# A change to a kernel

A Trainium2 kernel in raw Bass. Each change is traced through the code before it is run; then its result is given, and at the end why.

## The inputs

From the reference program:

~~~python
kernel_name = 'mk_sandwich_d1_jaxref_r8_c51f67'
~~~

The reference program's inputs, by name, type and shape:

~~~text
L0_attn_hidden_states: float32 [1, 1024, 256]
L0_attn_q_a_w: float32 [192, 256]
L0_attn_q_a_ln_w: float32 [192]
L0_attn_q_b_w: float32 [3072, 192]
L0_attn_kv_a_w: float32 [1088, 256]
L0_attn_kv_a_ln_w: float32 [64]
L0_attn_kv_b_w: float32 [4096, 64]
L0_attn_o_w: float32 [256, 2048]
L0_attn_sp_q_w: float32 [256, 256]
L0_attn_sp_k_w: float32 [256, 256]
L0_attn_sp_v_w: float32 [256, 256]
L0_attn_sp_o_w: float32 [256, 256]
L0_attn_gate_w: float32 [2, 256]
L0_attn_gate_b: float32 [2]
L0_ffn_up_kernel: float32 [256, 1024]
L0_ffn_up_bias: float32 [1024]
L0_ffn_down_kernel: float32 [1024, 256]
L0_ffn_down_bias: float32 [256]
~~~

## The kernel

This version passes the check below. Parts that the changes do not touch are left out, as marked.

~~~python
from contextlib import ExitStack
import numpy as np
import concourse.bass as bass
from concourse import mybir
F32 = mybir.dt.float32
F32R = mybir.dt.float32r
I32 = mybir.dt.int32
ALU = mybir.AluOpType
ACT = mybir.ActivationFunctionType
AX = mybir.AxisListType.X
P = 128
S, HID = 1024, 256
H, NOPE, ROPE, DV = 16, 128, 64, 128
DQ = NOPE + ROPE
QR, LAT = 192, 64
# ... lines 16 to 18 left out
NK = HID // P
NP = H // 2
HALF = 512
# ... lines 22 to 25 left out
def prologue(nc, a, d, g, sem):
    jobs = [("w1T", k) for k in range(NK)] + [("xT", k, 0) for k in range(NK)] + [("spT", 0)]
# ... lines 28 to 32 left out
    index = {j: n for n, j in enumerate(jobs)}
# ... lines 34 to 36 left out
    by_act = [j in act_jobs for j in jobs]
    with ExitStack() as ctx:
        def sb(name, shape, dt=F32):
            return ctx.enter_context(nc.sbuf_tensor(name, shape, dt))
        bank = [ctx.enter_context(nc.psum_tensor(f"a_bank{i}", [P, HALF], F32)) for i in range(8)]
# ... lines 42 to 67 left out
        ident, cpair, gates, xT, wst = g["ident"], g["cpair"], g["gates"], g["ctx67"], g["wst"]
# ... lines 69 to 77 left out
        ev_act = sem("ev_act")
        ev_dve = sem("ev_dve")
# ... lines 80 to 95 left out
        def evacuated(eng, n):
            for s, flag in ((ev_act, True), (ev_dve, False)):
                count = sum(b == flag for b in by_act[:n + 1])
                if count:
                    eng.wait_ge(s, count)
# ... lines 101 to 111 left out
        def sync_program(sp):
# ... lines 113 to 124 left out
            for h in range(2):
                rows = heads[NOPE:DQ].rearrange("d (n two) r -> d n two r", two=2)[:, :, h, :]
                at = slice(64 * h, 64 * h + 64)
                sp.dma_start(wpe[at, :, 0:QR], rows).then_inc(s_wpe, 16)
                sp.dma_start(wpe[at, :, QR:256], rows[:, :, P:QR]).then_inc(s_wpe, 16)
            sp.dma_start(lnq[:, :], a["q_a_ln_w"].rearrange("(a n) -> a n", a=1).broadcast_to((P, QR))).then_inc(s_ln, 16)
            sp.dma_start(lnkv[:, :], a["kv_a_ln_w"].rearrange("(a n) -> a n", a=1).broadcast_to((P, LAT))).then_inc(s_ln, 16)
            sp.dma_start(gate_b[:, :], a["gate_b"].rearrange("(a n) -> a n", a=1).broadcast_to((P, 2))).then_inc(s_ln, 16)
# ... lines 133 to 145 left out
        def pool_program(pool):
            own = [0]
            def link(ins):
                own[0] += 1
                ins.then_inc(pool_own, 1)
# ... lines 151 to 157 left out
            for q in range(2):
# ... lines 159 to 169 left out
                pool.tensor_tensor(g["xl"][:, q, :], xT[:, q, :], g["xh"][:, q, :].bitcast(F32),
                                   ALU.subtract).then_inc(xl_ready, 1)
        def tensor_program(pe):
            def transposes(n, blocks):
                at = 0
                for src in blocks:
                    k, m = src.shape[0], src.shape[1]
                    mm = pe.transpose(bank[n % 8][0:m, at:at + k], src, ident[0:k, 0:k])
                    at += k
                mm.then_inc(pe_job, 1)
# ... lines 180 to 259 left out
        def scalar_program(act):
            for n, job in enumerate(jobs):
                if job[0] in split:
# ... lines 263 to 265 left out
                    act.activation(hi_of(job), bank[n % 8][:, :], ACT.Copy).then_inc(hi_ready, 1)
                elif by_act[n]:
                    act.wait_ge(pe_job, n + 1)
                    act.activation(*plain(n), ACT.Copy).then_inc(ev_act, 1)
# ... lines 270 to 276 left out
                if job in (("proj1", 3), ("proj1", 7)):
                    k = job[1] // 4
                    evacuated(act, index[("xT", k, 1)])
                    act.activation(g["xh"][:, k, :], xT[:, k, :], ACT.Copy).then_inc(xh_ready, 1)
# ... lines 281 to 283 left out
                if job == ("lat1", 0):
                    evacuated(act, n)
                    act.activation(wst[:, 0, 0:6, :].rearrange("p c j -> p (c j)"),
                                   wall[0][:, 0, :, :].rearrange("p c j -> p (c j)"), ACT.Copy).then_inc(w0_hi, 1)
        def vector_program(dve):
            own = [0]
            def link(ins):
                own[0] += 1
                ins.then_inc(dve_own, 1)
# ... lines 293 to 301 left out
            for q in range(2):
                dve.wait_ge(rstd_ready, q + 1)
                for t in range(4 * q, 4 * q + 4):
                    dve.tensor_scalar(xn[:, t, :], xn[:, t, :], mv[:, t, 0:1], rstd[:, t:t + 1],
                                      ALU.subtract, ALU.mult).then_inc(xn_ready, 1)
            def normalise(q):
                dve.wait_ge(rms_ready, q + 1)
                if q == 0:
                    dve.wait_ge(s_ln, 48)
                for t in range(4 * q, 4 * q + 4):
                    dve.scalar_tensor_tensor(cpair[:, t, :, :],
                                             m1[:, t, QR:QR + LAT].unsqueeze(1).broadcast_to((P, 2, LAT)), rms[:, 1, t:t + 1],
                                             lnkv[:, :].unsqueeze(1).broadcast_to((P, 2, LAT)), ALU.mult, ALU.mult)
                for t in range(4 * q, 4 * q + 4):
                    ins = dve.scalar_tensor_tensor(m1[:, t, 0:QR], m1[:, t, 0:QR], rms[:, 0, t:t + 1],
                                                   lnq[:, :], ALU.mult, ALU.mult)
                link(ins)
                four = slice(4 * q, 4 * q + 4)
                dve.tensor_copy(m1[:, four, QR:256], m1[:, four, P:QR]).then_inc(norm_ready, 1)
            for n, job in enumerate(jobs):
                kind = job[0]
                if kind in split:
# ... lines 324 to 326 left out
                    if kind == "qm1T":
                        dve.tensor_tensor(hi[64:P, :], src[64:P, :], hi[64:P, :].bitcast(F32),
                                          ALU.subtract).then_inc(ev_dve, 1)
                    else:
                        lo = (sp_stage(job)[1] if kind == "spqk" else
                              g["kyl" if kind == "cT" else "qm0l"][:, half_of(job[1])])
                        dve.tensor_tensor(lo, src[:, :], hi.bitcast(F32), ALU.subtract).then_inc(ev_dve, 1)
                elif not by_act[n]:
                    dve.wait_ge(pe_job, n + 1)
                    dve.tensor_copy(*plain(n)).then_inc(ev_dve, 1)
                if kind == "proj1" and job[1] % 4 == 3:
# ... lines 338 to 344 left out
                    if q:
# ... lines 346 to 349 left out
                        dve.tensor_tensor(gl[:, :, :], gl[:, :, :], gmax[:, :].unsqueeze(2).broadcast_to((P, NT, 2)),
                                          ALU.subtract).then_inc(logits, 1)
# ... lines 352 to 360 left out
                if job == ("lat1", 0):
                    dve.wait_ge(w0_hi, 1)
                    dve.tensor_tensor(wst[:, 0, 6:12, :].rearrange("p c j -> p (c j)"),
                                      wall[0][:, 0, :, :].rearrange("p c j -> p (c j)"),
                                      wst[:, 0, 0:6, :].rearrange("p c j -> p (c j)").bitcast(F32),
                                      ALU.subtract).then_inc(w0_lo, 1)
        done = {"evacuated": evacuated, "index": index, "last": len(jobs) - 1, "w0_lo": w0_lo, "xh_ready": xh_ready,
# ... lines 368 to 433 left out
def attention(nc, a, d, g, sem, done):
# ... lines 435 to 437 left out
    x_index = {}
# ... lines 439 to 443 left out
    with ExitStack() as ctx:
        def sb(name, shape, dt=F32):
            return ctx.enter_context(nc.sbuf_tensor(name, shape, dt))
        NX = 3
        xb = [ctx.enter_context(nc.psum_tensor(f"xb{i}", [P, 2, HALF], F32)) for i in (1, 2)]
        pvm = ctx.enter_context(nc.psum_tensor("pvm", [P, HALF], F32))
        pvp = ctx.enter_context(nc.psum_tensor("pvp", [P, HALF], F32))
        xb.insert(0, ctx.enter_context(nc.psum_tensor("xb0", [P, 2, HALF], F32)))
# ... lines 452 to 456 left out
        ep = sb("ep", [P, 8, HALF])
        acc = sb("acc", [P, 2, HALF])
        pq = sb("pq", [P, 2, 2, HALF], F32R)
        with nc.sbuf_tensor("pk_f", [P, 2, 2, S], F32) as pk_f:
            pass
        pk = sb("pk", [P, 2, 2, S], F32R)
# ... lines 463 to 465 left out
        mr = sb("mr", [P, S], F32R)
# ... lines 467 to 470 left out
        ctxr = sb("ctxr", [P, HALF])
        sums = sb("sums", [P, HALF])
        pvr = sb("pvr", [P, HALF])
        prec = sb("prec", [P, HALF])
        rs = sb("rs", [P, 2 * HALF // P])
        prs = sb("prs", [P, 4 * HALF // P])
        amax = sb("amax", [P, S // 32])
        inv = sb("inv", [P, S // 32])
        wraw = sb("wraw", [P, 6, P])
        ident, cpair, xT = g["ident"], g["cpair"], g["ctx67"]
        spT = pattern_weights(g)
        SK = [(0, 0, 1), (0, 1, 0), (0, 1, 1), (1, 1, 0), (1, 1, 1)]
        sk_out = [tuple(g[n][:, 1, h * HALF:(h + 1) * HALF] for n in names) for names, h in (
# ... lines 484 to 486 left out
        oT = ep[:, :, :].rearrange("p a b -> p (a b)").rearrange("p (h n) -> p h n", n=HID)
        wv = acc[:, :, :].rearrange("p a b -> p (a b)").rearrange("p (h l) -> p h l", l=LAT)
        spo_nat = [t[:, 0:HID] for t in (ctxr, sums)]
# ... lines 490 to 502 left out
        x_ready = sem("x_ready")
# ... lines 504 to 530 left out
        ctx_ready = sem("ctx_ready")
# ... lines 532 to 548 left out
        ctx_back = sem("ctx_back")
        pat_back = [sem(f"pat_back{i}") for i in range(2)]
        DIRECT = 2 * NP - 2
        PDIRECT = NP - 2
        NSTACK = 12
        QUANTIZE, SIGN = QSTEPS + 2, 15
        NBACK = 4 + 1 + 4 * PDIRECT + DIRECT
        LAST = ORDER[3]
        def x_bank(v, tile):
            return xb[x_index[(v, *tile)] % NX]
        def x_wait(eng, v, tile):
            eng.wait_ge(x_ready, x_index[(v, *tile)] + 1)
        def x_emptied(eng, v, tile):
# ... lines 562 to 565 left out
            n = sum(t[1] not in ("T", "M") and (t[1] in BY_ACT) == kind and i <= x_index[(v, *tile)]
                    for t, i in x_index.items())
# ... lines 568 to 570 left out
        def order_of(v, u):
            return 4 * v + ORDER.index(u)
        def half_of(i):
            return slice(i * HALF, (i + 1) * HALF)
        def weights_at(v, s):
            return v + 1 < NP and s == (9 if v else 13)
        def sync_program(sp):
            def load_stacks(v, parts=(0, 1)):
                quad, b = v // 2, v % 2
                for w in parts:
                    cols = slice(0, S) if w else half_of(v % 2)
# ... lines 582 to 596 left out
            def load_minus_one(b):
                sp.wait_ge(sel_set, 3)
                for j in range(2):
                    row = 64 * j + 3 * PD
                    sp.dma_start(pk[row:row + 1, b, :, :].rearrange("p t (c n) -> p (t c) n", n=P).bitcast(F32),
                                 sel[64 * j:64 * j + 1, :].bitcast(F32).unsqueeze(1).broadcast_to((1, 2 * S // P, P))
# ... lines 603 to 608 left out
            def first_slot():
                sp.wait_ge(done["sp_stored"], 96)
                sp.wait_ge(done["pe_job"], done["index"][("pe1T", 1)] + 1)
# ... lines 612 to 614 left out
                sp.wait_ge(done["w_stored"], 16)
                sp.wait_ge(done["w0_lo"], 1)
                sp.dma_start(o_nat, a["o_w"].rearrange("(m p) n -> p m n", p=P)).then_inc(ow_in, 16)
                sp.wait_ge(done["pe_job"], done["last"] + 1)
                sp.dma_start(wv, a["kv_b_w"].rearrange("(h d) l -> d h l", d=NOPE + DV)[NOPE:NOPE + DV]
                             ).then_inc(ow_in, 16)
                done["store_weights"](sp, 1)
# ... lines 622 to 632 left out
                for q in range(4):
                    sp.dma_start(d["vp"][q].rearrange("p (t n) -> p t n", t=NT),
                                 vf.rearrange("p (t n) -> p t n", n=HID)[:, :, 64 * q:64 * q + 64]).then_inc(vstored, 16)
# ... lines 636 to 666 left out
            def load_late(c):
                rows = a["ffn_down"].rearrange("(k p) n -> p k n", p=P)[:, 4 * (c - 2):4 * (c - 1), :]
                sp.dma_start(late[c - 2].rearrange("p (k n) -> p k n", n=HID), rows).then_inc(late_in[c - 2], 16)
# ... lines 670 to 679 left out
            def gather(n):
                v, i = n // 2 + 1 + n % 2, n % 2
                x_emptied(sp, v, ("S", i))
# ... lines 683 to 685 left out
            def spread(n):
# ... lines 687 to 689 left out
                for h in range(2):
                    sp.dma_start(sums[64 * h:64 * h + 64, :], d["rec"][n, h:h + 1, :].broadcast_to((64, HALF))
# ... lines 692 to 698 left out
            def spread_pattern(it):
                sp.wait_ge(prec_done, it + 1)
                sp.dma_start(d["prec"][it].rearrange("h (p c) -> (h p) c", p=32), prs[:, :]).then_inc(prec_stored, 16)
                if it:
                    sp.wait_ge(pat_ready, it)
                    sp.wait_ge(pat_stored, 16 * min(it, PDIRECT))
                    if it == NP - 1:
                        sp.wait_ge(pat_back[0], 64)
# ... lines 707 to 709 left out
                for hh in range(4):
                    sp.dma_start(prec[32 * hh:32 * hh + 32, :], d["prec"][it, hh:hh + 1, :].broadcast_to((32, HALF))
                                 ).then_inc(prec_in, 16)
            def load_weights_back():
                for j in range(4):
                    sp.dma_start((rot if j < 2 else rc)[:, j % 2, :], d["vo"][j]).then_inc(ctx_back, 16)
                sp.dma_start(g["xh"][:, 0, :].bitcast(F32), d["ffn"]).then_inc(ctx_back, 16)
                load_late(2)
                load_late(3)
            def load_patterns(its):
                for it in its:
                    sp.wait_ge(pat_stored, 16 * (it + 1))
                    for hh in range(4):
                        at = 64 * (it // 2 % 2) + PD * hh
                        sp.dma_start(pattern_tile(g, it // 4, it % 2)[at:at + PD, :],
                                     d["pat"][it, 32 * hh:32 * hh + PD, :]).then_inc(ctx_back, 16)
            def move_pattern(it):
                sp.wait_ge(pat_ready, it + 1)
                for hh in range(4):
                    at = 64 * (it // 2 % 2) + PD * hh
                    sp.dma_start(pattern_tile(g, it // 4, it % 2)[at:at + PD, :],
                                 prec[32 * hh:32 * hh + PD, :]).then_inc(pat_back[it - PDIRECT], 16)
            def load_contexts(pairs):
                for pair in pairs:
                    sp.wait_ge(ctx_stored, 16 * (2 * pair + 2))
                    for half in range(2):
                        sp.dma_start(context_tile(g, pair)[:, half_of(half)], d["ctx"][pair, :, half_of(half)]
                                     ).then_inc(ctx_back, 16)
# ... lines 738 to 741 left out
            for v in slots:
# ... lines 743 to 780 left out
                if 2 <= v <= NP:
                    sp.wait_ge(ctx_ready, 2 * (v - 2) + 2)
                    sp.dma_start(d["ctx"][v - 2, :, HALF:S], ctxr[:, :]).then_inc(ctx_stored, 16)
# ... lines 784 to 799 left out
                if v == NP:
# ... lines 801 to 803 left out
                    done["load_residual"](sp)
                if v == NP + 1:
                    move_pattern(NP - 1)
                    done["load_biases"](sp)
# ... lines 808 to 811 left out
                if 1 <= v < NP:
                    sp.wait_ge(ctx_ready, 2 * (v - 1) + 1)
                    sp.dma_start(d["ctx"][v - 1, :, 0:HALF], ctxr[:, :]).then_inc(ctx_stored, 16)
# ... lines 815 to 818 left out
            sp.wait_ge(ctx_back, 16 * NBACK)
            for s in pat_back:
                sp.wait_ge(s, 64)
        def pool_program(pool):
            pool.wait_ge(done["pe_job"], done["last"] + 1)
            done["evacuated"](pool, done["last"])
            pool.wait_ge(done["s_const"], 32)
# ... lines 826 to 844 left out
            def rope_lo_of(v, u):
# ... lines 846 to 849 left out
                pool.tensor_tensor(lo[:, v % 2, half], rc[:, n % 2, :], hi[:, v % 2, half].bitcast(F32),
                                   ALU.subtract).then_inc(rope_lo, 1)
            def add(it, s):
# ... lines 853 to 857 left out
                if kt == 1:
                    if q == 1:
                        x_wait(pool, it + 1, ("S", 0))
                    elif it >= 1:
                        x_wait(pool, it + 1, ("S", 1))
# ... lines 863 to 879 left out
        def scalar_program(act):
            def produce(v, u):
                tile, n = x_bank(v, ("P", u)), order_of(v, u)
# ... lines 883 to 887 left out
                act.activation(raw[:, n % 2, :], tile[:, 0, :], ACT.Copy).then_inc(raw_ready, 1)
                if u < 2:
                    act.activation(qyh[:, v % 2, half_of(u)], tile[:, 1, :], ACT.Copy).then_inc(lat_hi, 1)
            def x_tile(v, tile):
# ... lines 892 to 898 left out
                elif kind == "sk":
                    if i == 0:
                        act.wait_ge(done["sp_stored"], 96)
                    if i == 4:
                        act.wait_ge(sk_stored[0], 32)
                    act.activation(sk_out[i][0], src[:, 0, :], ACT.Copy).then_inc(sk_hi, 1)
                elif kind == "sv":
                    act.activation(vf[:, half_of(i)], src[:, 0, :], ACT.Copy).then_inc(x_act, 1)
# ... lines 907 to 920 left out
                elif kind == "oT":
                    if i == 0:
                        act.wait_ge(done["w_stored"], 32)
                    to = oT[:, 2 * i:2 * i + 2, :] if i < 8 else g["spoT"][:, :, :]
                    act.activation(to.rearrange("p h n -> p (h n)"), src[:, 0, :], ACT.Copy).then_inc(x_act, 1)
                elif kind == "vo":
                    act.activation(vo_out[i][:, :], src[:, 0, :], ACT.Copy).then_inc(x_act, 1)
                elif kind == "S":
                    n = 2 * (v - 2) + 1 if i else 2 * (v - 1)
                    if n:
                        act.wait_ge(ctx_ready, n)
                    act.activation(sums[:, :], src[:, 0, :], ACT.Copy).then_inc(x_act, 1)
            def rope_hi_of(v, u):
# ... lines 934 to 936 left out
                act.activation(to, rc[:, n % 2, :], ACT.Copy).then_inc(rope_hi, 1)
            for v in slots:
                it = v - 1
                for s in range(NS):
                    if s == 1 and v >= 2 or s == 9 and 1 <= v <= NP:
                        n = 2 * (v - 2) + 1 if s == 1 else 2 * it
                        act.wait_ge(pvm_done, NT * (n + 1))
                        if n:
                            act.wait_ge(ctx_ready, n)
# ... lines 946 to 948 left out
                        act.activation(ctxr[:, :], pvm[:, :], ACT.Copy).then_inc(ctx_out, 1)
                    if s == 2 and v >= 2:
# ... lines 951 to 953 left out
                        act.activation(pvr[:, :], pvp[:, :], ACT.Copy).then_inc(pat_out, 1)
# ... lines 955 to 958 left out
                    if weights_at(v, s):
                        act.wait_ge(wraw_in, 16 * (v + 1))
                        act.activation(wst[:, (v + 1) % 2, 0:6, :].rearrange("p c j -> p (c j)"),
                                       wraw[:, :, :].rearrange("p c j -> p (c j)"), ACT.Copy).then_inc(w_hi, 1)
        def vector_program(dve):
            def produce(v, u):
                tile, n = x_bank(v, ("P", u)), order_of(v, u)
# ... lines 966 to 969 left out
                if n == 0:
                    dve.wait_ge(done["s_const"], 32)
                if u < 2:
                    dve.tensor_tensor(rc[:, n % 2, :], tile[:, 0, :], g["cos"][:, half], ALU.mult).then_inc(cos_done, 1)
                    dve.wait_ge(lat_hi, 2 * v + u + 1)
                    dve.tensor_tensor(qyl[:, v % 2, half], tile[:, 1, :], qyh[:, v % 2, half].bitcast(F32),
                                      ALU.subtract).then_inc(x_dve, 1)
                else:
                    dve.tensor_tensor(rc[:, n % 2, :], tile[:, 0, :], g["cos"][:, half], ALU.mult).then_inc(x_dve, 1)
            def x_tile(v, tile):
# ... lines 980 to 982 left out
                if kind == "sk":
                    hi, lo = sk_out[i]
                    dve.wait_ge(sk_hi, i + 1)
                    dve.tensor_tensor(lo, x_bank(v, tile)[:, 0, :], hi.bitcast(F32), ALU.subtract).then_inc(x_dve, 1)
# ... lines 987 to 1010 left out
            def main_division(n):
# ... lines 1012 to 1017 left out
                dve.tensor_tensor(to, ctxr[:, :], sums[:, :], ALU.mult).then_inc(ctx_ready, 1)
# ... lines 1019 to 1039 left out
            def link(ins):
                links[0] += 1
                ins.then_inc(q_own, 1)
# ... lines 1043 to 1045 left out
            def quantize(c, step):
                spread = lambda t: t[:, :].unsqueeze(2).broadcast_to((P, S // 32, 32))
# ... lines 1048 to 1102 left out
            for v in range(NP + 1):
                for s in range(NS):
# ... lines 1105 to 1107 left out
                    if weights_at(v, s):
                        dve.wait_ge(w_hi, v + 1)
                        dve.tensor_tensor(wst[:, (v + 1) % 2, 6:12, :].rearrange("p c j -> p (c j)"),
                                          wraw[:, :, :].rearrange("p c j -> p (c j)"),
                                          wst[:, (v + 1) % 2, 0:6, :].rearrange("p c j -> p (c j)").bitcast(F32),
                                          ALU.subtract).then_inc(w_lo, 1)
                    for _ in range(quantized_at(v, s)):
                        if q_step < 4 * QSTEPS:
                            quantize(*divmod(q_step, QSTEPS))
                            q_step += 1
            def last_quantized():
                for step in range(q_step, 4 * QSTEPS):
                    quantize(*divmod(step, QSTEPS))
            return {"main_reciprocal": main_reciprocal, "main_division": main_division, "last_quantized": last_quantized,
                    "pattern_reciprocal": pattern_reciprocal, "pattern_division": pattern_division}
        def tensor_program(pe):
# ... lines 1124 to 1127 left out
            def paired(out, pairs, rows):
                for n, (w, x) in enumerate(pairs):
                    for h in range(2):
                        at = slice(64 * h, 64 * h + rows)
                        mm = pe.matmul(out[:, h, :], w[at, :], x[at, :], start=(n == 0), stop=(n == len(pairs) - 1))
                return mm
            def main_scores(it, s, out):
                q, kt, b = s // NT, s % NT, it % 2
                keys, queries = slice(kt * P, (kt + 1) * P), half_of(q)
# ... lines 1137 to 1175 left out
            def x_tile(v, tile):
                kind, i = tile
                n = x_index[(v, *tile)]
# ... lines 1179 to 1181 left out
                else:
                    done["evacuated"](pe, done["last"] - 6 + 2 * n)
# ... lines 1184 to 1187 left out
                elif kind == "P":
                    if i == ORDER[0] and v:
                        pe.wait_ge(w_lo, v)
                    if v == 0:
                        if i == ORDER[0]:
                            pe.wait_ge(done["w0_lo"], 1)
                        if i < 2:
                            done["evacuated"](pe, done["index"][("qm1T", i)])
                        else:
                            pe.wait_ge(done["xh_ready"], 2)
                            pe.wait_ge(done["xl_ready"], 2)
                    hi, lo = ([wst[:, b, 6 * part + c, :] for c in range(6)] for part in range(2))
                    half = half_of(i % 2)
                    if i < 2:
                        qm0h, qm0l, qm1 = g["qm0h"][:, half], g["qm0l"][:, half], g["qm1"][:, half]
                        qm1u = g["qm1u"][:, half]
                        for part, upper in enumerate((qm1, qm1u)):
                            at = slice(64 * part, 64 * part + 64)
# ... lines 1206 to 1211 left out
                    else:
                        pairs = []
                        for k in range(NK):
# ... lines 1215 to 1222 left out
                elif kind == "mm":
# ... lines 1224 to 1228 left out
                    queries, keys = slice(q * HALF + t, (q + 1) * HALF, 4), half_of(kt)
                    mm = paired(out, [(qxh[:, pair % 2, queries], kxh[:, pair % 2, keys]),
                                      (qyh[:, pair % 2, queries], kyh[:, keys])], 64)
                elif kind == "sk":
                    w, m, h = SK[i]
                    mm = passes(out[:, 0, :], [(spT[w][:, k, m * P:(m + 1) * P], xT[:, k, half_of(h)])
                                               for k in range(NK)])
                elif kind == "sv":
                    for j in range(2):
                        t = 2 * i + j
                        mm = passes(out[:, 0, j * HID:(j + 1) * HID],
                                    [(xT[:, k, t * P:(t + 1) * P], spT[2][:, k, :]) for k in range(NK)])
# ... lines 1241 to 1251 left out
                elif kind == "vo":
                    x_emptied(pe, 0, ("oT", 8))
                    for j in range(2):
                        for h in range(2):
                            hd = 2 * (2 * i + j) + h
                            mm = pe.matmul(out[64 * h:64 * h + 64, 0, j * HID:(j + 1) * HID], wv[:, hd, :],
                                           oT[:, hd, :], start=True, stop=True)
                elif kind == "S":
# ... lines 1260 to 1266 left out
                mm.then_inc(x_ready, 1)
# ... lines 1268 to 1274 left out
                        main_values(v - 1, s - 1)
                    if s == 1 and v >= 2:
                        pattern_values(v - 2, NT - 1)
                    if s >= 3 and s % 2 and 1 <= v <= NP:
                        pattern_values(v - 1, (s - 3) // 2)
    last_in = [max((i, t) for t, i in x_index.items() if i % NX == place)[1] for place in range(NX)]
    def bank_emptied(pe, n):
        if n in (4, 5):
            pe.wait_ge(*((ctx_out, 2 * NP) if n == 4 else (pat_out, NP)))
# ... lines 1284 to 1290 stand in the diff
    if pair >= 6:
        return g["ctx67"][:, pair - 6, :]
    return g[PAIRED[pair]][:, 0, :].bitcast(F32)
def pattern_tile(g, quads, half):
    n = 2 * quads + half
    return g["wst"][:, n // 3, 4 * (n % 3):4 * (n % 3) + 4, :].rearrange("p c j -> p (c j)").bitcast(F32)
def output_projection(pe, g, out, t):
    half, tq = divmod(t, 4)
    for j in range(NP):
        vo = g["rot" if j < 4 else "rc"][:, j // 2 % 2, j % 2 * HID:(j % 2 + 1) * HID]
        pe.matmul(out[:, 0:HID], context_tile(g, j)[:, t * P:(t + 1) * P], vo, start=(j == 0), stop=(j == NP - 1))
    for j in range(2):
        mm = pe.matmul(out[:, HID:2 * HID], pattern_tile(g, j, half)[:, tq * P:(tq + 1) * P],
                       g["spoT"][:, j, :], start=(j == 0), stop=(j == 1))
    return mm
def epilogue(nc, a, d, g, sem, done, out):
    finals = [range(0, 4), range(4, 6), range(6, 8)]
# ... lines 1308 to 1318 stand in the diff
            return ctx.enter_context(nc.sbuf_tensor(name, shape, dt))
        banks = [ctx.enter_context(nc.psum_tensor(f"c_bank{i}", [P, HALF], F32)) for i in range(8)]
        bank = [banks[(n + FIRST_BANK) % 8] for n in range(8)]
        wup, wdn = g["xh"], g["xl"][:, :, :].rearrange("p a b -> p (a b)").rearrange("p (k n) -> p k n", n=HID)
        spare = [g[t][:, 1, :] for t in PAIRED] + [g["kyh"][:, :], g["kyl"][:, :]]
        spare = [t[:, h * HALF:(h + 1) * HALF] for t in spare for h in range(2)]
        hhi, hlo = spare[:8], spare[8:]
# ... lines 1326 to 1339 stand in the diff
        scrap = sb("scrap", [P, 1])
        ident, gates = g["ident"], g["gates"]
# ... lines 1342 to 1348 stand in the diff
        ya_added = sem("ya_added")
        var_ready = sem("var_ready")
        gelu_out = sem("gelu_out")
        rstd_ready = sem("c_rstd_ready")
        x2_ready = sem("x2_ready")
        pool_own = sem("c_pool_own")
        x2_hi = sem("x2_hi")
        h_hi = [sem(f"h_hi{i}") for i in range(2)]
        h_lo = [sem(f"h_lo{i}") for i in range(2)]
        y_ready = sem("y_ready")
# ... lines 1359 to 1366 stand in the diff
            if count:
                eng.wait_ge(gelu_out, count)
                last = [j for j in jobs[:n + 1] if j[0] == "up" and j[1:] in hi_by_act]
                eng.wait_ge(h_hi[0], len(last))
        hi_by_act = [(q, m) for q in range(2) for m in range(8) if q == 0 or m % 2 == 0]
        def wait_hi(eng, q, m):
            flag = (q, m) in hi_by_act
            n = sum(((j, k) in hi_by_act) == flag for j in range(2) for k in range(8) if 8 * j + k <= 8 * q + m)
            eng.wait_ge(h_hi[0 if flag else 1], n)
        def load_residual(sp):
# ... lines 1377 to 1383 stand in the diff
            for t in range(NT):
                sp.wait_ge(y_ready, t + 1)
                sp.dma_start(o[:, t, :], x2[:, t, :]).then_inc(stored, 16)
            sp.wait_ge(stored, 16 * NT)
        def pool_program(pool):
            def root(n):
                kind, tiles = order[n]
                some = rstd[:, kind, tiles[0]:tiles[-1] + 1]
                pool.wait_ge(var_ready, n + 1)
                pool.tensor_scalar(some, mv[:, kind, tiles[0]:tiles[-1] + 1, 1], 1e-5, None, ALU.add).then_inc(pool_own, 1)
                pool.wait_ge(pool_own, n + 1)
                pool.tensor_tensor(some, some, g["mhalf"][:, 0:len(tiles)], ALU.pow).then_inc(rstd_ready, 1)
# ... lines 1396 to 1401 stand in the diff
            lo_of_gelu(0, 3)
            root(14)
# ... lines 1404 to 1418 stand in the diff
                    evacuated(pe, n - 8)
                else:
                    done["bank_emptied"](pe, (n + FIRST_BANK) % 8)
                if kind == "o":
                    t = job[1]
                    if t == 0:
                        pe.wait_ge(*done["ctx_back"])
                    if t % 4 == 0:
                        pe.wait_ge(done["ctx_ready"], 2 * NP - 1 + t // 4)
                        pe.wait_ge(done["pat_back"][t // 4], 64)
                    output_projection(pe, g, o, t).then_inc(job_done, 1)
                elif kind == "xT":
                    k, q = job[1:]
                    pe.wait_ge(x2_ready, 4 * q + 4)
                    transposes(n, [x2[:, 4 * q + j, k * P:(k + 1) * P] for j in range(4)])
# ... lines 1434 to 1461 stand in the diff
                    t = job[1]
                    if t >= 4:
                        act.wait_ge(ya_added, t - 3)
                    act.activation(ya[:, t % 4, :], o[:, HID:2 * HID], ACT.Copy, scale=gates[:, t, 1:2]).then_inc(ya_scaled, 1)
                if kind == "xT":
                    k, q = job[1:]
                    act.activation(x2h[:, k, q * HALF:(q + 1) * HALF], o[:, :], ACT.Copy).then_inc(x2_hi, 1)
# ... lines 1469 to 1475 stand in the diff
                    act.activation(hf[:, m % NHF, :], o[:, :], ACT.Gelu_apprx_tanh, bias=ub[:, m:m + 1]).then_inc(gelu_out, 1)
                    if (q, m) in hi_by_act:
                        if q and m == 0:
# ... lines 1479 to 1489 stand in the diff
                count[0] += 1
                ins.then_inc(own, 1)
                dve.wait_ge(own, count[0])
            def bn_stats(tiles, srcs):
                for t, s in zip(tiles, srcs):
                    ins = dve.bn_stats(stats[:, t, :], s)
                link(ins)
            def bn_aggregate(kind, tiles):
                for t in tiles:
                    ins = dve.bn_aggr(mv[:, kind, t, :], stats[:, t, :])
                ins.then_inc(var_ready, 1)
            def normalise(kind, tiles, dsts, srcs):
                dve.wait_ge(rstd_ready, order.index((kind, tiles)) + 1)
                for t, dst, s in zip(tiles, dsts, srcs):
                    ins = dve.tensor_scalar(dst, s, mv[:, kind, t, 0:1], rstd[:, kind, t:t + 1], ALU.subtract, ALU.mult)
                return ins
            def mix(t):
                n, y = index[("o", t)], ya[:, t % 4, :]
                dve.wait_ge(ya_scaled, t + 1)
                dve.scalar_tensor_tensor(y, bank[n % 8][:, 0:HID], gates[:, t, 0:1], y, ALU.mult, ALU.add).then_inc(ev_dve, 1)
                evacuated(dve, n)
                bn_stats([t], [y])
                bn_aggregate(0, [t])
            def first_norm(t):
                y, r = ya[:, t % 4, :], res[:, t, :]
                link(normalise(0, range(t, t + 1), [y], [y]))
                if t == 0:
                    dve.wait_ge(res_in, 16)
                dve.tensor_tensor(r, r, y, ALU.add).then_inc(ya_added, 1)
                dve.wait_ge(ya_added, t + 1)
                bn_stats([t], [r])
                bn_aggregate(1, [t])
            def second_norm(t):
# ... lines 1523 to 1542 stand in the diff
            def lo_of_input(q):
                for k in range(NK):
                    n = index[("xT", k, q)]
                    half = slice(q * HALF, (q + 1) * HALF)
                    dve.wait_ge(x2_hi, 2 * q + k + 1)
                    dve.tensor_tensor(x2l[:, k, half], bank[n % 8][:, :], x2h[:, k, half].bitcast(F32),
                                      ALU.subtract).then_inc(ev_dve, 1)
            def split_gelu(q, m):
                if (q, m) not in hi_by_act:
                    dve.wait_ge(gelu_out, 8 * q + m + 1)
                    if q and m == 1:
                        dve.wait_ge(job_done, index[("down", 0, 1)] + 1)
                    dve.tensor_copy(hhi[m], hf[:, m % NHF, :]).then_inc(h_hi[1], 1)
                if m % 2 == 0:
                    wait_hi(dve, q, m)
                    dve.tensor_tensor(hlo[m], hf[:, m % NHF, :], hhi[m].bitcast(F32), ALU.subtract).then_inc(h_lo[0], 1)
# ... lines 1559 to 1565 left out
            second_norm(0)
            first_norm(1)
            attention_rest["pattern_division"](NP - 1)
            for t in range(2, 6):
                mix(t)
                second_norm(t - 1)
                if t == 5:
                    lo_of_input(0)
                first_norm(t)
# ... lines 1575 to 1580 stand in the diff
            second_norm(6)
            first_norm(7)
            split_gelu(0, 4)
# ... lines 1584 to 1593 stand in the diff
NAMES = {
    "x": "L0_attn_hidden_states", "q_a_w": "L0_attn_q_a_w", "q_a_ln_w": "L0_attn_q_a_ln_w",
    "q_b_w": "L0_attn_q_b_w", "kv_a_w": "L0_attn_kv_a_w", "kv_a_ln_w": "L0_attn_kv_a_ln_w",
    "kv_b_w": "L0_attn_kv_b_w", "o_w": "L0_attn_o_w", "sp_q_w": "L0_attn_sp_q_w",
    "sp_k_w": "L0_attn_sp_k_w", "sp_v_w": "L0_attn_sp_v_w", "sp_o_w": "L0_attn_sp_o_w",
    "gate_w": "L0_attn_gate_w", "gate_b": "L0_attn_gate_b", "ffn_up": "L0_ffn_up_kernel",
    "up_bias": "L0_ffn_up_bias", "ffn_down": "L0_ffn_down_kernel", "down_bias": "L0_ffn_down_bias",
}
def build(nc, a, out):
    def scratch(name, shape, dt=F32):
        return nc.dram_tensor(name, shape, dt, kind="Internal").ap()
    d = {
        "wst": scratch("wst_d", (NP, P, 6 * P)),
        "spqk": scratch("spqk_d", (2, 2, HID, S)),
        "vp": scratch("vp_d", (4, P, NT * 64)),
        "ctx": scratch("ctx_d", (NP, P, S)),
        "pat": scratch("pat_d", (NP, P, HALF)),
        "vo": scratch("vo_d", (4, P, HALF)),
        "ffn": scratch("ffn_d", (P, S)),
        "sign": scratch("sign_d", (2, P, S)),
        "rec": scratch("rec_d", (2 * NP, 2, HALF)),
        "prec": scratch("prec_d", (NP, 4, HALF)),
    }
    with ExitStack() as ctx:
        def sb(name, shape, dt=F32):
            return ctx.enter_context(nc.sbuf_tensor(name, shape, dt))
        g = {"ident": sb("ident", [P, P]), "gates": sb("gates", [P, NT, 2]), "mhalf": sb("mhalf", [P, 2 * NT])}
        with ExitStack() as inner:
            def sbi(name, shape, dt=F32):
                return inner.enter_context(nc.sbuf_tensor(name, shape, dt))
# ... lines 1624 to 1628 left out
            g |= two_types({"qm0h": [P, S], "qm0l": [P, S], "qm1": [P, S]})
            g["qm1u"] = sbi("qm1u", [P, S], F32R)
            g |= {
                "cos": sbi("cos", [P, S]), "sin": sbi("sin", [P, S]),
                "cpair": sbi("cpair", [P, NT, 2, LAT]),
                "xh": sbi("xh", [P, NK, S], F32R), "xl": sbi("xl", [P, NK, S], F32R),
                "kyh": sbi("kyh", [P, S], F32R), "kyl": sbi("kyl", [P, S], F32R),
            }
            g |= two_types({n: [P, 2, S] for n in PAIRED})
            g |= two_types({"work": [P, 2, S]})
            g |= {"ctx67": g["work_f"], "wst": sbi("wst", [P, 2, NW, P], F32R)}
            phase = inner.enter_context(ExitStack())
            def sem(name):
                return phase.enter_context(nc.semaphore(name))
            before, done = prologue(nc, a, d, g, sem)
            g |= {
                "raw": sbi("raw", [P, 2, HALF]), "rot": sbi("rot", [P, 2, HALF]), "rc": sbi("rc", [P, 2, HALF]),
                "em": sbi("em", [P, 8, HALF]), "spoT": sbi("spoT", [P, 2, HID]),
            }
            after = attention(nc, a, d, g, sem, done)
            last = epilogue(nc, a, d, g, sem, done, out)
            block = phase.enter_context(nc.Block())
            @block.sync
            def _(sp):
                before[0](sp)
                after[0](sp)
                last[0](sp)
            @block.gpsimd
            def _(pool):
                before[1](pool)
                after[1](pool)
                last[1](pool)
            @block.tensor
            def _(pe):
                before[2](pe)
                after[2](pe)
                last[2](pe)
            @block.scalar
            def _(act):
                before[3](act)
                after[3](act)
                last[3](act)
            @block.vector
            def _(dve):
                before[4](dve)
                last[4](dve, after[4](dve))
            phase.close()
def constants():
# ... lines 1677 to 1683 left out
    angle = np.outer(inv_freq, np.arange(S, dtype=f32)).astype(f32)
# ... lines 1685 to 1687 left out
def kernel(**inputs):
# ... lines 1689 to 1692 left out
    for short, name in NAMES.items():
        v = np.ascontiguousarray(inputs[name])
        if short in ("up_bias", "down_bias"):
# ... lines 1696 to 1700 left out
    out = nc.dram_tensor("out_0", (1, S, HID), F32, kind="ExternalOutput").ap()
# ... lines 1702 to 1704 left out
~~~

## The check

Each version is built for the chip and then run in the instruction-level simulator with its race detector on. The run must end, and the outputs must be finite and agree with the reference within bounds. A version can fail by a data race, a semaphore race, a deadlock, NaN or inf, wrong values, a read of memory that it has not written, or a refusal by the build. The simulator fills memory that was never written with NaN and refuses most reads of bytes that still belong to an earlier tile.

## Change 1, to the kernel above

~~~diff
--- before.py
+++ after.py
@@ -1284,7 +1284,7 @@
         else:
             v, *tile = last_in[{0: 1, 1: 2, 3: 0}[n // 2]]
             x_emptied(pe, v, tuple(tile))
-    done |= {"bank_emptied": bank_emptied, "ctx_back": (ctx_back, 16 * NBACK), "ctx_ready": ctx_ready, "pat_back": pat_back}
+    done |= {"scores_done": (x_ready, x_index[(NP + 1, "S", 1)] + 1), "bank_emptied": bank_emptied, "ctx_back": (ctx_back, 16 * NBACK), "ctx_ready": ctx_ready, "pat_back": pat_back}
     return sync_program, pool_program, tensor_program, scalar_program, vector_program
 PAIRED = ("kxh", "kxl", "qxh", "qxl", "qyh", "qyl")
 def context_tile(g, pair):
@@ -1308,11 +1308,9 @@
     order = [(kind, range(t, t + 1)) for t in range(NT) for kind in range(2)] + [(2, tiles) for tiles in finals]
     jobs = [("o", t) for t in range(6)] + [("xT", k, 0) for k in range(NK)] + [("o", 6)]
     jobs += [("up", 0, m) for m in range(4)] + [("o", 7)] + [("up", 0, m) for m in range(4, 8)]
-    jobs += [("down", 0, 0)] + [("xT", k, 1) for k in range(NK)] + [("down", 0, 1)] + [("up", 1, m) for m in range(8)]
-    jobs += [("yT", j) for j in range(2)] + [("down", 1, m) for m in range(2)]
-    jobs += [("yT", 2 + j) for j in range(2)]
+    jobs += [("down", 0, j) for j in range(2)] + [("xT", k, 1) for k in range(NK)]
+    jobs += [("up", 1, m) for m in range(8)] + [("down", 1, j) for j in range(2)]
     index = {j: n for n, j in enumerate(jobs)}
-    by_act = [j[0] == "down" for j in jobs]
     FIRST_BANK = 6
     with ExitStack() as ctx:
         def sb(name, shape, dt=F32):
@@ -1326,14 +1324,16 @@
         NHF = 4
         x2h = sb("x2h", [P, NK, S], F32R)
         x2l = sb("x2l", [P, NK, S], F32R)
-        yT = sb("yT", [P, 2, HALF])
+        rows = sb("bias_rows", [P, HID])
+        rows_hi = sb("bias_rows_hi", [P, HID], F32R)
+        bias = sb("bias_parts", [P, HID], F32R)
+        both = sb("bias_ones", [P, HID], F32R)
         res = sb("res", [P, NT, HID])
         hf = sb("hf", [P, NHF, HALF])
         ya = sb("ya", [P, 4, HID])
         yf = sb("yf", [P, 4, HID])
         x2 = sb("x2", [P, NT, HID])
         ub = sb("ub", [P, 8])
-        db = sb("db", [P, 2])
         stats = sb("c_stats", [P, NT, 6])
         mv = sb("c_mv", [P, 3, NT, 2])
         rstd = sb("c_rstd", [P, 3, NT])
@@ -1342,7 +1342,10 @@
         res_in = sem("res_in")
         bias_in = sem("bias_in")
         job_done = sem("c_pe_job")
-        ev_act = sem("c_ev_act")
+        ev_down = sem("ev_down")
+        cleared_bias = sem("cleared_bias")
+        row_hi = sem("row_hi")
+        row_set = sem("row_set")
         ev_dve = sem("c_ev_dve")
         own = sem("c_own")
         ya_scaled = sem("ya_scaled")
@@ -1359,8 +1362,8 @@
         stored = sem("stored")
         ups = [j[0] == "up" for j in jobs]
         def evacuated(eng, n):
-            for s, flag in ((ev_act, True), (ev_dve, False)):
-                count = sum(b == flag and not u for b, u in zip(by_act[:n + 1], ups[:n + 1]))
+            for s, kinds in ((ev_down, ("down",)), (ev_dve, ("o", "xT"))):
+                count = sum(j[0] in kinds for j in jobs[:n + 1])
                 if count:
                     eng.wait_ge(s, count)
             count = sum(ups[:n + 1])
@@ -1377,7 +1380,9 @@
             sp.dma_start(res[:, :, :], a["x"].rearrange("b (t p) n -> p (b t) n", p=P)).then_inc(res_in, 16)
         def load_biases(sp):
             sp.dma_start(ub[:, :], a["up_bias"]).then_inc(bias_in, 16)
-            sp.dma_start(db[:, :], a["down_bias"]).then_inc(bias_in, 16)
+            for r in (0, 32):
+                sp.dma_start(rows[r:r + 1, :].rearrange("o (m p) -> o m p", p=P), a["down_bias"].rearrange("p m -> m p").unsqueeze(0),
+                             allow_slow_non_contiguous=True).then_inc(bias_in, 16)
         done |= {"load_residual": load_residual, "load_biases": load_biases}
         def sync_program(sp):
             o = out.rearrange("b (t p) n -> p (b t) n", p=P)
@@ -1396,6 +1401,13 @@
             def lo_of_gelu(q, m):
                 wait_hi(pool, q, m)
                 pool.tensor_tensor(hlo[m], hf[:, m % NHF, :], hhi[m].bitcast(F32), ALU.subtract).then_inc(h_lo[1], 1)
+            pool.wait_ge(*done["scores_done"])
+            pool.memset(bias[:, :].bitcast(F32), 0.0).then_inc(cleared_bias, 1)
+            pool.memset(both[:, :].bitcast(F32), 0.0).then_inc(cleared_bias, 1)
+            pool.wait_ge(cleared_bias, 2)
+            for r in (0, 32):
+                pool.memset(both[r:r + 1, :].bitcast(F32), 1.0).then_inc(cleared_bias, 1)
+            pool.wait_ge(cleared_bias, 4)
             for n in range(14):
                 root(n)
             lo_of_gelu(0, 1)
@@ -1404,15 +1416,40 @@
             lo_of_gelu(0, 5)
             root(15)
             lo_of_gelu(0, 7)
+            root(16)
             for m in (1, 3, 5, 7):
                 lo_of_gelu(1, m)
-            for n in range(16, 19):
+            for n in range(17, 19):
                 root(n)
         def tensor_program(pe):
             def transposes(n, blocks):
                 for j, src in enumerate(blocks):
                     mm = pe.transpose(bank[n % 8][:, j * P:(j + 1) * P], src, ident[:, :])
                 mm.then_inc(job_done, 1)
+            def down_products(n, q):
+                def parts(t, ks):
+                    out = bank[(n + t // 2) % 8][:, t % 2 * HID:(t % 2 + 1) * HID]
+                    tokens = slice(t * P, (t + 1) * P)
+                    for k in ks:
+                        pe.matmul(out, hhi[k][:, tokens], wdn[:, k, :], start=False, stop=False)
+                        mm = pe.matmul(out, hlo[k][:, tokens], wdn[:, k, :], start=False, stop=(k == 7 and t % 2 == 1))
+                    return mm
+                if q == 0:
+                    pe.wait_ge(row_set, 2)
+                    pe.wait_ge(cleared_bias, 4)
+                for j in range(2):
+                    pe.matmul(bank[(n + j) % 8][:, :], both[0:64, 0:P], bias[0:64, :].unsqueeze(1).broadcast_to((64, 2, HID)),
+                              start=True, stop=False)
+                for k in range(6):
+                    pe.wait_ge(h_lo[k % 2], 4 * q + k // 2 + 1)
+                    for t in range(4):
+                        parts(t, (k,))
+                for k in (6, 7):
+                    pe.wait_ge(h_lo[k % 2], 4 * q + k // 2 + 1)
+                for j in range(2):
+                    for t in (2 * j, 2 * j + 1):
+                        mm = parts(t, (6, 7))
+                    mm.then_inc(job_done, 1)
             for n, job in enumerate(jobs):
                 kind, o = job[0], bank[n % 8]
                 if n >= 8:
@@ -1434,28 +1471,20 @@
                 elif kind == "up":
                     q, m = job[1:]
                     half = slice(q * HALF, (q + 1) * HALF)
-                    evacuated(pe, index[("xT", 1, q)])
+                    pe.wait_ge(ev_dve, sum(j[0] in ("o", "xT") for j in jobs[:index[("xT", 1, q)] + 1]))
                     for i, (k, x) in enumerate([(k, x) for k in range(NK) for x in (x2h, x2l)]):
                         mm = pe.matmul(o[:, :], wup[:, k, m * P:(m + 1) * P], x[:, k, half], start=(i == 0), stop=(i == 3))
                     mm.then_inc(job_done, 1)
                 elif kind == "down":
-                    q, m = job[1:]
-                    for k in range(8):
-                        if m == 0:
-                            pe.wait_ge(h_lo[k % 2], 4 * q + k // 2 + 1)
-                        pe.matmul(o[:, :], wdn[:, k, m * P:(m + 1) * P], hhi[k], start=(k == 0), stop=False)
-                        mm = pe.matmul(o[:, :], wdn[:, k, m * P:(m + 1) * P], hlo[k], start=False, stop=(k == 7))
-                    mm.then_inc(job_done, 1)
-                elif kind == "yT":
-                    q, j = divmod(job[1], 2)
-                    pe.wait_ge(ev_act, sum(by_act[:index[("down", q, 1)] + 1]))
-                    transposes(n, [yT[:, m, (2 * j + t) * P:(2 * j + t + 1) * P] for t in range(2) for m in range(2)])
+                    if job[2] == 0:
+                        evacuated(pe, n - 7)
+                        down_products(n, job[1])
         def scalar_program(act):
             ups = 0
             act.activation(scrap[:, :], g["mhalf"][:, 0:1], ACT.Gelu_apprx_tanh)
             for n, job in enumerate(jobs):
                 kind, o = job[0], bank[n % 8]
-                if kind == "yT":
+                if kind == "down":
                     continue
                 act.wait_ge(job_done, n + 1)
                 if kind == "o":
@@ -1469,7 +1498,10 @@
                 elif kind == "up":
                     q, m = job[1:]
                     if ups == 0:
-                        act.wait_ge(bias_in, 32)
+                        act.wait_ge(bias_in, 48)
+                        act.wait_ge(cleared_bias, 1)
+                        act.activation(bias[0:1, :], rows[0:1, :], ACT.Copy).then_inc(row_set, 1)
+                        act.activation(rows_hi[32:33, :], rows[32:33, :], ACT.Copy).then_inc(row_hi, 1)
                     if ups >= NHF:
                         t = ups - NHF
                         act.wait_ge(h_lo[t % 2], t // 2 + 1)
@@ -1479,11 +1511,6 @@
                             act.wait_ge(job_done, index[("down", 0, 1)] + 1)
                         act.activation(hhi[m], o[:, :], ACT.Gelu_apprx_tanh, bias=ub[:, m:m + 1]).then_inc(h_hi[0], 1)
                     ups += 1
-                elif kind == "down":
-                    q, m = job[1:]
-                    if q:
-                        act.wait_ge(job_done, index[("yT", 1)] + 1)
-                    act.activation(yT[:, m, :], o[:, :], ACT.Identity, bias=db[:, m:m + 1]).then_inc(ev_act, 1)
         def vector_program(dve, attention_rest):
             count = [0]
             def link(ins):
@@ -1523,20 +1550,19 @@
                 normalise(1, range(t, t + 1), [x2[:, t, :]], [res[:, t, :]]).then_inc(x2_ready, 1)
             def final_norm(i, stage):
                 tiles = finals[i]
-                srcs = [bank[index[("yT", t // 2)] % 8][:, t % 2 * HID:(t % 2 + 1) * HID] for t in tiles]
+                srcs = [bank[index[("down", t // 4, t // 2 % 2)] % 8][:, t % 2 * HID:(t % 2 + 1) * HID] for t in tiles]
                 y = [yf[:, t % 4, :] for t in tiles]
-                last = index[("yT", tiles[-1] // 2)]
+                last = index[("down", tiles[-1] // 4, tiles[-1] // 2 % 2)]
                 if stage == 0:
                     dve.wait_ge(job_done, last + 1)
                     bn_stats(tiles, srcs)
                     bn_aggregate(2, tiles)
                 elif stage == 1:
-                    ins = normalise(2, tiles, y, srcs)
-                    ins.then_inc(ev_dve, 1)
+                    normalise(2, tiles, y, srcs).then_inc(ev_down, 1)
                     if i == 0:
-                        evacuated(dve, last - 1)
-                        dve.engine_nop().then_inc(ev_dve, 1)
-                    evacuated(dve, last)
+                        dve.wait_ge(ev_down, 1)
+                        dve.engine_nop().then_inc(ev_down, 1)
+                    dve.wait_ge(ev_down, i + 2)
                 elif stage == 2:
                     for t in tiles:
                         dve.tensor_tensor(x2[:, t, :], res[:, t, :], yf[:, t % 4, :], ALU.add).then_inc(y_ready, 1)
@@ -1575,6 +1601,9 @@
             mix(6)
             second_norm(5)
             first_norm(6)
+            dve.wait_ge(row_hi, 1)
+            dve.wait_ge(cleared_bias, 1)
+            dve.tensor_tensor(bias[32:33, :], rows[32:33, :], rows_hi[32:33, :].bitcast(F32), ALU.subtract).then_inc(row_set, 1)
             split_gelu(0, 0)
             split_gelu(0, 2)
             mix(7)
@@ -1584,10 +1613,12 @@
             second_norm(7)
             split_gelu(0, 6)
             lo_of_input(1)
-            for m in range(8):
+            final_norm(0, 0)
+            split_gelu(1, 0)
+            final_norm(0, 1)
+            for m in range(1, 8):
                 split_gelu(1, m)
-            for stage in range(3):
-                final_norm(0, stage)
+            final_norm(0, 2)
             for i, stage in ((1, 0), (2, 0), (1, 1), (1, 2), (2, 1), (2, 2)):
                 final_norm(i, stage)
     return sync_program, pool_program, tensor_program, scalar_program, vector_program
~~~

### Trace

**1. Hunks in order.**
- `done` gains `scores_done` = (x_ready, index of S(NP+1,1) + 1).
- `jobs`: the yT jobs go; down jobs become token-major pairs. `by_act` goes.
- Buffers: yT [P,2,512] and db go; `rows`, `rows_hi`, `bias`, `both`, each [P,256], come.
- Semaphores: ev_act goes; ev_down, cleared_bias, row_hi, row_set come. `evacuated` is recounted.
- `load_biases`: two row DMAs, so bias_in totals 48.
- Pool: four memsets, and root(16) moves up.
- PE: `down_products`, a narrower wait for `up`, no yT.
- ACT: down is skipped, two row copies are added.
- - DVE: final_norm reads the down banks, a low-row subtract is added, final_norm(0, 0) and final_norm(0, 1) move up.

**2. Job numbers.** o0–o5 = 0–5, xT(·,0) = 6,7, o6 = 8, up(0,0..3) = 9–12, o7 = 13, up(0,4..7) = 14–17, down(0,·) = 18,19, xT(·,1) = 20,21, up(1,·) = 22–29, down(1,·) = 30,31. Banks mod 8: down(0) uses 2,3; xT uses 4,5; up(1) uses 6,7,0..5; down(1) uses 6,7. job_done gets one increment per job, two inside `down_products`, so it ends at 32.

**3. Is each bank free when down writes it?** At n=18 the loop waits `evacuated(pe, 10)`, and `evacuated(pe, n - 7)` adds job 11, both up jobs, with gelu_out ≥ 3 and h_hi[0] ≥ 3. At n=30 the waits cover jobs 22 and 23: gelu_out ≥ 10, h_hi[0] ≥ 9. up(1,1) is not in hi_by_act, so its high part is copied from hf and not from the bank. Both banks are free.

**4. Who frees down(0)?** up(1,4), n=26, takes bank 2 and waits ev_down ≥ 1; n=27 waits ≥ 2. `normalise(2, tiles, y, srcs).then_inc(ev_down, 1)` sits on the last of four reads on one in-order engine, so value 1 already covers banks 2 and 3. The nop follows a wait for 1 and makes 2. The later stages give 3 and 4, matching `i + 2`. ev_dve counts 12 at xT(1,1); mixes and lo_of_input run in job order.

**5. Does the shorter `up` wait lose anything?** The new threshold is 8 for q=0 and 12 for q=1. x2h is ordered through x2_hi ahead of lo_of_input; x2l is what lo_of_input writes. The output bank has its own `evacuated(pe, n - 8)`. Down(0) banks are not operands. Nothing is lost.

**6. Does the moved norm deadlock?** DVE: lo_of_input(1) needs ACT at job 20, which needs PE past down(0), needing h_lo 4 and 4. Pool gives lo_of_gelu(0,7) before root(16). final_norm(0,0) waits job_done ≥ 20 and raises var_ready to 17, which root(16) wants. split_gelu(1,0) needs up(1,0), n=22, which waits only for jobs to 14 and ev_dve 12. final_norm(0,1) waits rstd_ready 17, then lets n=26 go. ACT for up(1,0..3) needs h_lo only up to 4 and 4. up(1,4) at ups=12 needs h_lo[0] ≥ 5, from split_gelu(1,0), already issued. No cycle.

**7. hhi and hlo reuse.** ACT at (1,0) and DVE at m=1 wait job_done ≥ index(down,0,1) + 1 = 20, and the last product of down(0) carries that increment. Pool and DVE low parts follow wait_hi. Ordered.

**8. Accumulation.** Each bank opens with a matmul of 64 contraction rows, 128 output rows and 2·256 = 512 columns, `start=True`. That sets the bits over all 512 columns; the later halves use start=False and add. No second start clears them, which agrees with the Trainium skill's PSUM page. Half t even never gets stop=True; that page says last_mm has no observable effect and permits synchronised reads. Whether the builder tracks stop is not shown. The bias matmul's rows 0–63 overlap the full array's rows, so this is not a pair of disjoint row tiles. Output [128,512] against moving [64,2,256] has equal element counts; no printed line tests the builder's acceptance.

**9. Bias values.** `both` is 1 in rows 0 and 32, zero elsewhere to 63. `bias` row 0 is the rounded high part, row 32 is rows − rows_hi. Their sum is added to every token, for both tiles. The hidden products are hhi·wdn + hlo·wdn over k=0..7, the transpose of the old form. Tiles 4q+t map to bank n + t//2, columns t%2·256; final_norm's indexing agrees.

**10. Bias order.** ACT and DVE wait cleared_bias ≥ 1. Can the second memset meet it first? Each Q7 core finishes its share of one before the next, so completions keep order. The ones wait for 2; PE waits 4 and row_set 2. ACT needs bias_in 48 = 16 + 32. DVE waits row_hi at up(0,0), job 9; that job needs ev_dve 8, given at t=5, before this wait. DVE operands all start at partition 32. PE reads only rows 0–63, all cleared.

**11. Reused SBUF.** Four buffers of 1024 bytes replace yT's 4096; db's few bytes go. The place belongs to attention buffers, possibly acc. Pool waits S(NP+1,1), the last sum (n=15 gives v=9, i=1). The riskier write is the early DMA into `rows`, on SP. It follows move_pattern(NP-1), which waits pat_ready ≥ 8. That comes from pattern_division(NP-1), which DVE issues after second_norm(0), after mix(0)'s wait on ya_scaled, hence after PE's job o0 and all of attention's PE work. The write is ordered. Allocations at 463–465 and 467–470 are not printed.

**12. DMA shape.** Destination [1,2,128] and source [128,2] turned to [1,2,128] match; the reshape of down_bias is partly left out, but the old db [P,2] load fixes it. The element-wise source is flagged by keyword.

**13. yf and x2.** final_norm(0,2) reads yf before (1,1) overwrites slots 0,1. x2 tiles 0–3 were transposed long before; their stores wait y_ready.

**14. Weighing.** No race, cycle or unwritten read was found. The riskiest new access is the `rows` DMA over attention's memory, closed by `sp.wait_ge(pat_ready, it + 1)` in move_pattern. What remains is builder acceptance of the broadcast moving operand and the uneven stop flags. The forecast is a pass.

Verdict before the run: it passes the check (chance of passing: 80 in 100).

### Result

The version passed the check. It also gave the right result on a Trainium2 chip.

## Why change 1 passed

A near version deadlocked:

~~~text
DeadlockException: Deadlock detected!
simulate(): machine quiescent with 19 timeline(s) still parked — deadlock:
  core 0 I-10014: parked on SemWait { wait: SyncWait { sync_type: semaphore, id: 219, ant_name: Some("h_hi0"), wait_mode: sem_ge_imm, wait_value: Some(9), wait_reg: None }, receive_overhead_ns: 7 }
  core 0 I-1633: parked on SemWait { wait: SyncWait { sync_type: semaphore, id: 220, ant_name: Some("h_hi1"), wait_mode: sem_ge_imm, wait_value: Some(1), wait_reg: None }, receive_overhead_ns: 35 }
[cut]
~~~

From that version to this one:

~~~diff
--- before.py
+++ after.py
@@ -1472,5 +1472,5 @@
                     q, m = job[1:]
                     half = slice(q * HALF, (q + 1) * HALF)
-                    evacuated(pe, index[("xT", 1, q)])
+                    pe.wait_ge(ev_dve, sum(j[0] in ("o", "xT") for j in jobs[:index[("xT", 1, q)] + 1]))
                     for i, (k, x) in enumerate([(k, x) for k in range(NK) for x in (x2h, x2l)]):
                         mm = pe.matmul(o[:, :], wup[:, k, m * P:(m + 1) * P], x[:, k, half], start=(i == 0), stop=(i == 3))
~~~

The riskiest place is the DVE order `split_gelu(1, 0)` then `final_norm(0, 1)`. The first waits for h_hi[0] ≥ 9, which ACT gives at up(1,0), job 22. Only the second gives ev_down 1 and 2.

This version keeps PE out of that loop. Before the products of up(1,m) it waits `pe.wait_ge(ev_dve, ...)`, value 12: eight "o" and four "xT" jobs. That orders the x2l operand. The output bank has its own `evacuated(pe, n - 8)`, job 14, before any down job. PE first needs ev_down at job 26.

The near version waited `evacuated(pe, index[("xT", 1, q)])`. For q = 1 that is job 21, so it also demanded ev_down ≥ 2 for down(0,0) and down(0,1). PE waits for DVE's `final_norm(0, 1)`, DVE for ACT's h_hi[0], and ACT for PE's up(1,0).

The message names two waits. h_hi0 at 9 is likely DVE in `split_gelu(1, 0)`; h_hi1 at 1 is likely Pool in `lo_of_gelu(1, 1)`. PE's own wait is not in the printed part.

The deciding rule comes from the code: a wait must not ask for an increment that its own engine's later work must first enable. The chip run of this version was also right; the near version on a chip is not run.

The trace in hindsight. The forecast was right. Step 6 decided it: up(1,0) "waits only for jobs to 14 and ev_dve 12", so DVE can pass `split_gelu(1, 0)` and reach `final_norm(0, 1)`. Step 5 recounted the thresholds 8 and 12 correctly. 

Step 11 rested on left-out lines: the place of `mix(0)`, the increment of pat_ready in the pattern division, and the allocations. The result settles the two doubts of step 14: the build accepts the broadcast moving operand and the uneven stop flags, and the values agree in the simulator and on the chip.

To carry over. When work on one engine is moved behind a wait on a later job, recount every helper wait such as `evacuated` that the producing engine makes before that job, and check that none of its semaphores is raised only by the moved work.
